# A change to a kernel

A Trainium2 kernel in raw Bass. Each change is traced through the code before it is run; then its result is given, and at the end why.

## The inputs

From the reference program:

~~~python
kernel_name = 'mk_vit_tower_cls_d1_tok_img768_r4_720362'
~~~

The reference program's inputs, by name, type and shape:

~~~text
x: float32 [16, 3, 96, 96]
cls_tok: float32 [1, 1, 192]
L0_tok_W_emb: float32 [768, 192]
L0_tok_b_emb: float32 [192]
L0_tok_pos_embedding: float32 [1, 37, 192]
L0_tok_cls_token: float32 [1, 1, 192]
L0_attn_qkv_w: float32 [576, 192]
L0_attn_out_w: float32 [192, 192]
L0_attn_anchor_q: float32 [1, 12, 192]
L0_attn_w_local: float32 []
L0_attn_w_stride: float32 []
L0_attn_w_global: float32 []
L0_ffn_Wg: float32 [192, 8]
L0_ffn_W1: float32 [8, 192, 768]
L0_ffn_b1: float32 [8, 768]
L0_ffn_W2: float32 [8, 768, 192]
L0_ffn_b2: float32 [8, 192]
~~~

## The kernel

This version passes the check below. Parts that the changes do not touch are left out, as marked.

~~~python
from contextlib import ExitStack
import numpy as np
import concourse.bass as bass
from concourse import mybir
F32 = mybir.dt.float32
F32R = mybir.dt.float32r
I32 = mybir.dt.int32
U32 = mybir.dt.uint32
ALU = mybir.AluOpType
ACT = mybir.ActivationFunctionType
AX = mybir.AxisListType
IMAGES = 16
CH, SIDE, PATCH = 3, 96, 16
GRID = SIDE // PATCH
D = 192
SEQ = GRID * GRID + 2
TOK = IMAGES * SEQ
PER = 3
GTOK = PER * SEQ
GROUPS = -(-IMAGES // PER)
# ... lines 21 to 27 left out
KV = 2 * PER * TW
# ... lines 29 to 31 left out
E, DF = 8, 768
FCH = DF // 128
TOP = 2
SLOTS = 128
REGION = -(-TOK // SLOTS)
EXTRA = (TOP * TOK - 1) // SLOTS
TILES = E + EXTRA
EMPTY = E * REGION
PASS = DF // 2
AHEAD = 4
WARM = 30
HEAD = 128
TAIL = D - HEAD
# ... lines 45 to 51 stand in the diff
NY = 3
SPREAD = 2
BLOCKS = -(-TOK // 128)
SPREAD_BANKS = (0, 1, 2, 3, 7)
EPS_LN = 1e-5
EPS_DEN = 1e-6
ROWS = IMAGES * GRID
def group(g):
    n = min(PER, IMAGES - PER * g)
    return g * GTOK, n * SEQ, n
CONSTS = {
    "ident": (128, 128),
    "band": (GTOK + 1, GTOK),
    "blk": (HALF, HALF),
    "ablk": (HA, HALF),
    "parity": (HALF, 2),
    "pair": (HALF, TW),
    "vmask": (GTOK, 2 * PER),
    "strided": (GTOK, GTOK),
    "tri": (GTOK, E * E),
# ... lines 72 to 78 stand in the diff
    "tile": (1, EXTRA * E),
}
OFF = {}
_at = 0
for _n, (_p, _c) in CONSTS.items():
    OFF[_n] = _at
    _at += _c
LOADED = _at
CONST_COLS = _at + TOK
def constants():
    c = np.zeros((128, CONST_COLS), np.float32)
    def put(name, a):
        p, n = CONSTS[name]
        c[:p, OFF[name]:OFF[name] + n] = a.reshape(p, n)
    put("ident", np.eye(128))
    j, s = np.arange(GTOK)[:, None], np.arange(GTOK)[None, :]
    same = j // SEQ == s // SEQ
    band = same & (j >= s - WIN // 2) & (j < s + WIN - WIN // 2)
    pos = np.arange(GTOK) % SEQ
    padded = np.maximum(0, WIN // 2 - pos) + np.maximum(0, pos + (WIN - WIN // 2) - SEQ)
    put("band", np.concatenate([band, padded[None]], 0))
    h = np.arange(HALF) // HD
    put("blk", h[:, None] == h[None, :])
    put("parity", h[:, None] % 2 == np.arange(2)[None, :])
    put("pair", h[:, None] % 2 == (np.arange(TW) // HD)[None, :])
    put("ablk", (np.arange(HA) // ANCH)[:, None] == h[None, :])
    img = (np.arange(GTOK) // SEQ)[:, None] == np.arange(PER)[None, :]
    strided = img & ((np.arange(GTOK) % SEQ % STRIDE) == 0)[:, None]
    put("vmask", np.stack([strided, img], 1))
    put("strided", same & ((np.arange(GTOK) % SEQ % STRIDE) == 0)[:, None])
    e = np.arange(E)
    put("tri", np.broadcast_to((e[:, None] > e[None, :])[None], (GTOK, E, E)))
# ... lines 111 to 118 stand in the diff
    put("tile", np.broadcast_to(np.arange(EXTRA)[:, None], (EXTRA, E)))
    c[:, LOADED:] = np.arange(TOK)
    return c
def build(nc, x, cls_tok, w_emb, b_emb, pos_emb, cls0, qkv_w, out_w, anchor_q, w_loc, w_str, w_glo,
          wg, w1, b1, w2, b2, consts, out):
    sent = nc.dram_tensor("sent", (EMPTY + 1, SLOTS, ROW), F32).ap()
    sums = [nc.dram_tensor(f"sums{i}", (TOK + SLOTS, D), F32).ap() for i in range(2)]
    halves = nc.dram_tensor("halves", (2, E, DF), F32).ap()
    with ExitStack() as ctx:
        def pool(stack):
            def sb(name, shape, dt=F32):
                return stack.enter_context(nc.sbuf_tensor(name, shape, dt))
            return sb
        def sem(name):
            return ctx.enter_context(nc.semaphore(name))
        psum = ctx.enter_context(nc.psum_tensor("ps", [128, 8, 512], F32))
        ps = [psum[:, i, :] for i in range(8)]
# ... lines 136 to 145 left out
        row = sb("row", [GTOK, GROUPS, TOP, ROW])
        blank = sb("blank", [SLOTS, ROW])
# ... lines 148 to 158 left out
        sel = sb("sel", [GTOK, GROUPS, TOP, E])
        both = sb("both", [GTOK, GROUPS, E])
        run = sb("run", [GTOK, GROUPS + 1, E])
        pick = sb("pick", [GTOK, TOP, E])
        index = sb("index", [GTOK, GROUPS, TOP], U32)
# ... lines 164 to 181 left out
        pairw = sb("pairw", [HALF, 2 * PER, TW])
# ... lines 183 to 188 left out
        xhT = sb("xhT", [HALF + 1, 2, TOK])
# ... lines 190 to 196 left out
        posa = sb("posa", [SEQ, D])
        posb = sb("posb", [SEQ, D])
        xT = sb("xT", [128, KCH, TOK])
# ... lines 200 to 204 left out
        vm = sb("vm", [GTOK, 2, 2, PAIRS, 2 * PER, TW])
        kT = sb("kT", [HALF, 3, 2, GTOK + PER])
# ... lines 207 to 211 left out
        kvb = sb("kvb", [HALF, 2, 2, 2 * PER, TW])
# ... lines 213 to 215 left out
        reca = sb("reca", [HA, 2, 2, PER])
# ... lines 217 to 222 left out
        cT = sb("cT", [E, TOK])
        first = sb("first", [128, GROUPS, D])
        counts = sb("counts", [1, E])
        full = sb("full", [1, E, REGION - 1])
        tiles = sb("tiles", [1, 4, E])
        ge = sb("ge", [1, 2, EXTRA, E])
        tabf = sb("tabf", [1, 2, EXTRA])
        tab = sb("tab", [1, 2, EXTRA], I32)
        xs = sb("xs", [SLOTS, NS, ROW])
        xhi = sb("xhi", [128, 2, 2, SLOTS], F32R)
        xlo = sb("xlo", [128, 2, SLOTS], F32R)
        xend = sb("xend", [END, 2, SLOTS], F32R)
        hid = sb("hid", [SLOTS, DF])
        hidT = sb("hidT", [128, FCH, SLOTS])
        ys = sb("ys", [SLOTS, NY, D])
        token = sb("token", [SLOTS, TOK])
        which = sb("which", [SLOTS, SPREAD])
        hot = sb("hot", [SLOTS, SPREAD, TOK])
# ... lines 241 to 243 left out
        def const(name):
            p, n = CONSTS[name]
            return cst[:p, OFF[name]:OFF[name] + n]
        ident = const("ident")
        blk = const("blk")
        ablk = const("ablk")
        parity = const("parity")
        band = const("band")
        vmask = const("vmask")
        tri = const("tri")
        strided = const("strided")
        before = const("before")
# ... lines 256 to 261 left out
        pos_in = sem("pos_in")
        anc_in = sem("anc_in")
        wv_in = sem("wv_in")
        wg_in = sem("wg_in")
        w1_in = sem("w1_in")
        b1_in = sem("b1_in")
        bias_out = sem("bias_out")
        bias_in = sem("bias_in")
        dup_in = [sem(f"dup_in{i}") for i in range(len(REPEATS))]
        w2_in = sem("w2_in")
# ... lines 272 to 278 stand in the diff
        last_in = [sem(f"last_in{i}") for i in range(2)]
        added = [sem(f"added{i}") for i in range(2)]
        xs_in = [sem(f"xs_in{i}") for i in range(NS)]
        out_done = sem("out_done")
        pe_patch_turned = sem("pe_patch_turned")
        pe_base = sem("pe_base")
        pe_weights_turned = sem("pe_weights_turned")
        pe_embedded = sem("pe_embedded")
        pe_xhat_turned = sem("pe_xhat_turned")
        pe_qk = sem("pe_qk")
# ... lines 289 to 300 left out
        pe_places = sem("pe_places")
# ... lines 302 to 330 left out
        dv_places = sem("dv_places")
# ... lines 332 to 335 left out
        dv_tab = sem("dv_tab")
# ... lines 337 to 354 left out
        ac_x2 = sem("ac_x2")
# ... lines 356 to 384 left out
        gp_row = sem("gp_row")
        block = ctx.enter_context(nc.Block())
        def patches_of(wh, k):
            return xT[:, k, :].rearrange("p (b s) -> p b s", s=SEQ)[:, :, 2:SEQ].rearrange(
# ... lines 389 to 393 left out
        def load_rows(engine, c, i):
            engine.dma_start(ximg[i * IMAGES:(i + 1) * IMAGES, c].rearrange("p y w -> p (y w)"),
                             x.rearrange("b c (i y) w -> c i b (y w)", y=PATCH)[c, i]).then_inc(x_in[c], 16)
        def turned(u):
            return ps[u % 4][:, 0:3 * ROWS].rearrange("p (w i b) -> p w i b", w=3, b=IMAGES)
# ... lines 399 to 402 left out
        def place_bank(g):
            return {DIRECT - 1: ps[2], GROUPS - 1: ps[7]}.get(g, ps[4])
# ... lines 405 to 414 left out
        def store_block(engine, b):
            n = min(128, TOK - 128 * b)
# ... lines 417 to 423 left out
        def _(sp):
# ... lines 425 to 433 left out
            sp.dma_start(posa[1:SEQ, :], pos_emb[0]).then_inc(pos_in, 16)
            sp.dma_start(posb[1:2, :], cls0.rearrange("a b d -> (a b) d")).then_inc(pos_in, 16)
            sp.dma_start(posb[2:SEQ, :], b_emb.partition_broadcast(SEQ - 2)).then_inc(pos_in, 16)
# ... lines 437 to 444 left out
            for e in range(0, E, 2):
                sp.dma_start(w1s[:, e:e + 2, 0], w1[e:e + 2, 0:HEAD].rearrange("e p f -> p e f")).then_inc(w1_in, 16)
                sp.dma_start(w1s[0:TAIL, e:e + 2, 1], w1[e:e + 2, HEAD:D].rearrange("e p f -> p e f")).then_inc(w1_in, 16)
            sp.wait_ge(gp_blank, 1)
            sp.dma_start(sent.rearrange("r p c -> p r c"),
                         blank[:].unsqueeze(1).broadcast_to([SLOTS, EMPTY + 1, ROW])).then_inc(sent_blank, 16)
            sp.dma_start(sums[1][TOK:], blank[:, 0:D]).then_inc(sums_in, 16)
            sp.dma_start(sums[0][0:128 * BLOCKS].rearrange("(b p) c -> p b c", p=128),
                         blank[:, 0:D].unsqueeze(1).broadcast_to([128, BLOCKS, D])).then_inc(sums_zero, 16)
            sp.dma_start(sums[0][128 * BLOCKS:], blank[0:TOK + SLOTS - 128 * BLOCKS, 0:D]).then_inc(sums_zero, 16)
# ... lines 455 to 461 left out
            sp.dma_start(halves[1], b1lo.bitcast(F32)).then_inc(bias_out, 16)
            sp.wait_ge(bias_out, 32)
            sp.dma_start(w1s[TAIL:TAIL + 1, :, 1, :], halves[0:1]).then_inc(bias_in, 16)
            sp.dma_start(w1s[BIAS_LO:END, :, 1, :], halves[1:2]).then_inc(bias_in, 16)
            attention_over(sp)
            sp.dma_start(token[:], consts[:, LOADED:]).then_inc(token_in, 16)
            def repeat_high(e):
                sp.wait_ge(ac_w1_high, e + 1)
                batch = [e in b for b in REPEATS].index(True)
                sp.dma_start(w1hi[TAIL:128, e, 1, :].bitcast(F32), w1hi[0:TAIL, e, 1, :].bitcast(F32)).then_inc(dup_in[batch], 16)
# ... lines 472 to 478 stand in the diff
                    source = sent[j * REGION]
                else:
                    place_of = sp.value_load(tab[0:1, 1, j - E:j - E + 1], min_val=0, max_val=EMPTY)
                    source = sent[bass.ds(place_of, 1)].rearrange("r p c -> (r p) c")
                sp.dma_start(xs[:, j % NS, :], source).then_inc(xs_in[j % NS], 16)
            for j in range(3):
                load_tile(j)
            for e in REPEATS[1]:
                repeat_high(e)
            for j in range(3, NS):
                load_tile(j)
            for g in range(GROUPS):
                t0, n, _ = group(g)
                sp.wait_ge(dv_first, g + 1)
                sp.dma_start(sums[1][t0:t0 + n, :], first[0:n, g, :]).then_inc(sums_in, 16)
            for e in range(AHEAD, E):
                load_w2(e)
            for e in REPEATS[2]:
                repeat_high(e)
            sp.wait_ge(dv_tab, 1)
            for j in range(NS, TILES):
                sp.wait_ge(pe_tile_turned, j - NS + 1)
                sp.wait_ge(added[(j - NS) % 2], scatters_done(j - NS))
                load_tile(j)
            for j in (TILES - SPREAD - 2, TILES - SPREAD - 1):
                table = j % 2
                sp.wait_ge(added[table], scatters_done(j))
                sp.dma_start(before_last[table][:, 0:BLOCKS - 1],
                             sums[table][0:128 * (BLOCKS - 1)].rearrange("(b p) c -> p b c", p=128)).then_inc(last_in[table], 16)
                sp.dma_start(before_last[table][0:TOK - 128 * (BLOCKS - 1), BLOCKS - 1],
                             sums[table][128 * (BLOCKS - 1):TOK]).then_inc(last_in[table], 16)
            for b in range(0, BLOCKS, 2):
                store_block(sp, b)
            sp.wait_ge(out_done, 16 * BLOCKS)
        @block.tensor
        def _(pe):
            def hold_clock(bank, count):
                for _ in range(count):
                    pe.matmul(bank[:, 0:128], ones[:, 0:128], ones[:, 0:128], start=True, stop=True)
            pe.wait_ge(dv_one, 1)
            hold_clock(ps[4], WARM)
# ... lines 520 to 548 left out
            for k in range(KCH):
                turn_patches(k)
                if k == 1:
                    hold_clock(ps[4], 10)
                if k >= 2:
                    first_parts(k - 2)
                if k == 3:
                    hold_clock(ps[4], 4)
# ... lines 557 to 559 left out
            for k, part in enumerate((posa, posb)):
                last = pe.matmul(ps[5][0:GTOK, 0:D], const("repeat"), part[:], start=(k == 0), stop=(k == 1))
# ... lines 562 to 606 left out
            hold_clock(ps[1], 2)
            xhat_turn(0)
            hold_clock(ps[1], 2)
# ... lines 610 to 637 left out
            def outputs(g, i):
# ... lines 639 to 653 left out
                for kind in range(2):
                    for b in range(imgs):
                        cols = slice(b * SEQ, (b + 1) * SEQ)
                        for r in range(PAIRS):
                            rows = slice(TW * r, TW * (r + 1))
                            last = pe.matmul(ps[7][rows, i * GTOK + b * SEQ:i * GTOK + (b + 1) * SEQ],
                                             kvb[rows, g % 2, i, kind * PER + b, :], qx[rows, g % 2, kind, i, cols],
# ... lines 661 to 674 left out
            def turn_keys(g):
                t0, n, imgs = group(g)
                pe.wait_ge(ac_v, g + 1)
                for i in range(2):
                    keys = ktok[0:n, g % KS, i * HALF:(i + 1) * HALF]
                    c = i * (GTOK + PER)
                    pe.transpose(ps[3][0:HALF, c:c + n], keys, ident[0:n, 0:n])
                    last = pe.matmul(ps[3][0:HALF, c + n:c + n + imgs], keys, vmask[0:n, PER:PER + imgs], start=True, stop=True)
                last.then_inc(pe_keys_turned, 1)
            def turn_queries(g):
# ... lines 685 to 693 left out
                if g == 0:
                    pe.wait_ge(ac_keys_turned, 2)
                    hold_clock(ps[3], 3)
# ... lines 697 to 703 left out
            def through_anchors(g):
# ... lines 705 to 716 left out
                for i in range(2):
                    last = pe.matmul(ps[0][0:HA, 256 + i * PER:256 + i * PER + imgs], aq[:, i, :], kT[:, g % 3, i, n:n + imgs],
# ... lines 719 to 731 left out
            def scores(g, i):
                t0, n, _ = group(g)
                if i == 0:
# ... lines 735 to 738 left out
                    if g >= 4:
                        pe.wait_ge(dv_places, g - 3)
# ... lines 741 to 756 left out
            def x2_turn(g):
                t0, n, _ = group(g)
                pe.wait_ge(ac_x2, g + 1)
# ... lines 760 to 764 left out
                for i in range(2):
                    last = pe.transpose(x2_bank(g)[0:HALF, i * GTOK:i * GTOK + n],
                                        row[0:n, g, 0, i * HALF:(i + 1) * HALF], ident[0:n, 0:n])
# ... lines 768 to 775 left out
            def places(g):
# ... lines 777 to 782 left out
                else:
                    pe.wait_ge(dv_windows, 2 * min(g + 4, GROUPS))
                    if g >= 1:
                        pe.wait_ge(dv_places, g)
                pe.matmul(place_bank(g)[0:n, 0:E], before[0:n, 0:n], both[0:n, g, :], start=True, stop=False)
                pe.matmul(place_bank(g)[0:n, 0:E], ones[0:GTOK, 0:n], run[:, g, :], start=False, stop=True).then_inc(pe_places, 1)
# ... lines 789 to 798 left out
            def output_biases(gs):
# ... lines 800 to 802 left out
                pe.wait_ge(dv_places, GROUPS)
# ... lines 804 to 807 left out
            for t in range(GROUPS + 5):
                if t == 3:
                    pe.wait_ge(wg_in, 32)
                if GROUPS < t <= GROUPS + 2:
                    hold_clock(ps[3], 2)
# ... lines 813 to 815 left out
                if t == 2:
                    hold_clock(ps[5], 4)
# ... lines 818 to 822 left out
                if t == GROUPS + 2:
                    pe.wait_ge(ac_keys_turned, GROUPS)
                    hold_clock(ps[3], 4)
# ... lines 826 to 829 left out
                if t == GROUPS + 1:
                    hold_clock(ps[3], 2)
                if t == 3:
                    pe.wait_ge(ac_keys_turned, 3)
                    hold_clock(ps[3], 4)
# ... lines 835 to 844 left out
                if GROUPS <= t < GROUPS + 3:
                    hold_clock(ps[3], 2)
                if t == GROUPS + 3:
                    hold_clock(ps[3], 2)
                    pe.wait_ge(dv_h2, GROUPS - 1)
                    project_out(GROUPS - 1)
                    hold_clock(ps[3], 3)
                    x2_turn(GROUPS - 2)
                    hold_clock(ps[3], 1)
# ... lines 854 to 861 left out
                if t == GROUPS + 2:
                    hold_clock(ps[3], 4)
                if t == 3:
                    hold_clock(ps[3], 6)
# ... lines 866 to 869 left out
                if GROUPS <= t < GROUPS + 2:
                    hold_clock(ps[3], 2)
# ... lines 872 to 875 left out
                if t == GROUPS + 3:
                    hold_clock(ps[3], 3)
# ... lines 878 to 886 left out
            hold_clock(ps[3], 3)
# ... lines 888 to 891 left out
            pe.wait_ge(gp_own, 1)
            hold_clock(ps[3], 7)
            experts[0] = pe.value_load(own[0:1, 0:1], min_val=0, max_val=E - 1)
            turn_combine(range(4))
            hold_clock(ps[3], 7)
            experts[1] = pe.value_load(own[0:1, 1:2], min_val=0, max_val=E - 1)
            output_biases(range(2))
            hold_clock(ps[3], 3)
            output_biases(range(2, 4))
            hold_clock(ps[3], 2)
# ... lines 902 to 908 stand in the diff
            hold_clock(ps[3], 4)
            def turn_tokens(j):
                pe.wait_ge(xs_in[j % NS], 16 * (j // NS + 1))
                if j >= 2:
                    pe.wait_ge(dv_x_low, j - 1)
                pe.transpose(ps[j % 2][:, 0:SLOTS], xs[:, j % NS, 0:HEAD], ident)
                pe.transpose(ps[j % 2][:, SLOTS:2 * SLOTS],
                             xs[:, j % NS, HEAD:WIDE],
                             ident).then_inc(pe_tile_turned, 1)
            def of_expert(weights, expert):
                return weights[:, bass.ds(expert, 1)].rearrange("p e f -> p (e f)")
            def hidden(j, expert):
                pe.wait_ge(ac_x_high, j + 1)
                pe.wait_ge(dv_x_low, j + 1)
                for c in range(2):
# ... lines 924 to 931 left out
                    for n, (xx, ww) in enumerate(products):
# ... lines 933 to 955 left out
            def spread(j, blocks):
# ... lines 957 to 959 left out
                for b in blocks:
                    bank = SPREAD_BANKS[b]
                    n = min(128, TOK - 128 * b)
# ... lines 963 to 969 left out
            hold_clock(ps[3], 3)
            pe.wait_ge(bias_in, 32)
            for j in range(TILES + 1):
                if j < E:
                    pe.wait_ge(ac_w1_high, j + 1)
                    pe.wait_ge(dv_w1_low, j + 1)
                    for batch, repeated in enumerate(REPEATS):
# ... lines 977 to 980 left out
                elif j < TILES:
                    if j == E:
                        pe.wait_ge(dv_tab, 1)
                    experts[j] = pe.value_load(tab[0:1, 0, j - E:j - E + 1], min_val=0, max_val=E - 1)
# ... lines 985 to 1004 left out
        def _(ve):
            links = [0]
            def link(ins):
                links[0] += 1
                ins.then_inc(dv, 1)
                ve.wait_ge(dv, links[0])
            ve.memset(ones[:], 1.0).then_inc(dv_one, 1)
            ve.memset(posb[0:1, :], 0.0).then_inc(dv_posb_zero, 1)
            ve.memset(xT[:].rearrange("p k (b s) -> p k b s", s=SEQ)[:, :, :, 0:2], 0.0).then_inc(dv_class_zero, 1)
# ... lines 1014 to 1018 left out
            def anchor_features():
# ... lines 1020 to 1022 left out
                ve.scalar_tensor_tensor(anc[3][:], anc[0][:], 0.0, anc[2][:], ALU.max, ALU.add).then_inc(dv_anchors, 1)
# ... lines 1024 to 1031 left out
            def blend_from_largest():
                ve.wait_ge(wv_in, 48)
                link(ve.tensor_reduce(wv[:, 3:4], wv[:, 0:3], AX.X, ALU.max))
                ve.tensor_scalar(wvn[:, 0:3], wv[:, 0:3], wv[:, 3:4], None, ALU.subtract).then_inc(dv_band_diff, 1)
            def blend():
                ve.wait_ge(ac_band_exp, 1)
                link(ve.tensor_reduce(wv[:, 3:4], wv[:, 0:3], AX.X, ALU.add))
                link(ve.reciprocal(wvn[:, 3:4], wv[:, 3:4]))
                link(ve.tensor_scalar(wvn[:, 0:3], wv[:, 0:3], wvn[:, 3:4], None, ALU.mult))
            def blend_masks():
                ve.tensor_scalar(bandw[:], band[0:GTOK, :], wvn[:, 0:1], None, ALU.mult)
                for kind in range(2):
                    link(ve.tensor_scalar(pairw[:, kind * PER:(kind + 1) * PER, :],
                                          const("pair").unsqueeze(1).broadcast_to([HALF, PER, TW]),
                                          wvn[0:HALF, kind + 1:kind + 2], None, ALU.mult))
# ... lines 1047 to 1050 left out
            def embedded(g):
                n = group(g)[1]
                ve.wait_ge(pe_embedded, g + 1)
                ve.tensor_tensor(h[0:n, g, :], ps[6 + g % 2][0:n, 0:D], hbase[0:n, :], ALU.add).then_inc(dv_embedded, 1)
# ... lines 1055 to 1067 left out
            def scaled_queries(g):
                t0, n, _ = group(g)
                ve.tensor_tensor(prod[0:n, 2, :], qtok[0:n, g % KS, :], aqs[0:n, :], ALU.mult).then_inc(dv, 1)
                links[0] += 1
                ve.wait_ge(pe_key_sums, g + 1)
                ve.tensor_tensor(prod[0:n, 0:2, :], ps[4][0:n, 0:2 * D].rearrange("p (a c) -> p a c", a=2),
                                 qtok[0:n, g % KS, :].unsqueeze(1).broadcast_to([n, 2, D]), ALU.mult).then_inc(dv_key_sums, 1)
                ve.wait_ge(dv, links[0])
                ve.wait_ge(dv_key_sums, g + 1)
                link(ve.tensor_reduce(den[0:n], prod[0:n].rearrange("p a (h d) -> p a h d", d=HD), AX.X, ALU.add))
# ... lines 1078 to 1081 left out
                ve.tensor_tensor(qsc[0:n, g % 2].rearrange("p a (h d) -> p a h d", d=HD),
                                 qtok[0:n, g % KS, :].rearrange("p (h d) -> p h d", d=HD).unsqueeze(1).broadcast_to([n, 3, HEADS, HD]),
                                 den[0:n].unsqueeze(3).broadcast_to([n, 3, HEADS, HD]), ALU.mult).then_inc(dv_queries, 1)
            def over_anchors(g):
# ... lines 1086 to 1088 left out
                link(ve.tensor_scalar(r, ps[0][0:HA, 256:256 + 2 * PER].rearrange("p (i b) -> p i b", i=2)[:, :, 0:imgs],
# ... lines 1090 to 1093 left out
                ve.tensor_tensor(qas[:, g % 2, :, 0:n].rearrange("p i (b s) -> p i b s", s=SEQ),
                                 halves_of(ps[0][0:HA, 0:2 * GTOK], n).rearrange("p i (b s) -> p i b s", s=SEQ),
                                 r.unsqueeze(3).broadcast_to([HA, 2, imgs, SEQ]), ALU.mult).then_inc(dv_anchored, 1)
            def own_blocks(g):
# ... lines 1098 to 1100 left out
                ve.tensor_tensor(kvb[:, g % 2].rearrange("p i k c -> p i (k c)"),
                                 ps[5][0:HALF, 0:2 * KV].rearrange("p (i c) -> p i c", i=2),
                                 pairw[:].rearrange("p k c -> p (k c)").unsqueeze(1).broadcast_to([HALF, 2, KV]),
                                 ALU.mult).then_inc(dv_keys_values, 1)
            def windows(g, i):
                t0, n, _ = group(g)
                ve.wait_ge(pe_scores, 2 * g + i + 1)
                ve.tensor_tensor(at[0:n, g % 2, HH * i:HH * (i + 1), 0:n].rearrange("p (r a) s -> p r a s", a=2),
                                 psum[0:n, 4:7, 0:2 * n].rearrange("p r (a s) -> p r a s", a=2),
                                 bandw[0:n, 0:n].unsqueeze(1).unsqueeze(1).broadcast_to([n, PAIRS, 2, n]),
                                 ALU.mult).then_inc(dv_windows, 1)
            def residual(g):
                t0, n, _ = group(g)
                ve.wait_ge(pe_projected, g + 1)
                ve.tensor_tensor(h[0:n, g, :], ps[0][0:n, 0:D], h[0:n, g, :], ALU.add).then_inc(dv_h2, 1)
# ... lines 1116 to 1122 left out
            def take_places(g):
                n = group(g)[1]
                ve.wait_ge(pe_places, g + 1)
                ve.tensor_copy(slot[0:n, g, :], ps[4][0:n, 0:E]).then_inc(dv_places, 1)
                ve.wait_ge(dv_places, g + 1)
            def route(g, found):
# ... lines 1129 to 1137 left out
                link(ve.tensor_tensor(sel[0:n, g], topi[0:n, g, 0:TOP].unsqueeze(2).broadcast_to([n, TOP, E]),
                                      const("order")[0:n, :].unsqueeze(1).broadcast_to([n, TOP, E]), ALU.is_equal))
                ve.tensor_tensor(both[0:n, g, :], sel[0:n, g, 0, :], sel[0:n, g, 1, :], ALU.add).then_inc(dv_both, 1)
                ve.wait_ge(dv_both, 2 * g + 1)
                ve.tensor_tensor(run[:, g + 1, :], run[:, g, :], both[:, g, :], ALU.add).then_inc(dv_both, 1)
                ve.wait_ge(dv_both, 2 * g + 2)
            def route_kept(g):
                route(g, logit[0:group(g)[1], g, :])
            def route_direct(g):
                ve.wait_ge(pe_logits, g + 1)
                route(g, x2_bank(g)[0:group(g)[1], 256:256 + E])
            def shares(g):
                n = group(g)[1]
# ... lines 1151 to 1157 stand in the diff
                choose = ve.tensor_tensor(pick[0:n], sel[0:n, g], placed.unsqueeze(1).broadcast_to([n, TOP, E]), ALU.mult)
                if g >= DIRECT - 1:
                    choose.then_inc(dv_places, 1)
                    ve.wait_ge(dv_places, g + 1)
                else:
# ... lines 1163 to 1168 stand in the diff
                ve.wait_ge(pe_places, g + 1)
                send(g, place_bank(g)[0:group(g)[1], 0:E])
            def combine(g):
                n = group(g)[1]
                link(ve.tensor_scalar(part[0:n], sel[0:n, g, 0, :], row[0:n, g, 0, WIDE:WIDE + 1], None, ALU.mult))
                ve.scalar_tensor_tensor(comb[0:n, g, :], sel[0:n, g, 1, :], row[0:n, g, 1, WIDE:WIDE + 1], part[0:n],
                                        ALU.mult, ALU.add).then_inc(dv_combine, 1)
                ve.wait_ge(dv_combine, g + 1)
            ve.wait_ge(gp_route_zero, 3)
            ve.wait_ge(consts_in, 16)
            ve.wait_ge(gp_ktok_one, 1)
            patches_over(ve)
            for t in range(GROUPS + 5):
# ... lines 1182 to 1197 left out
                if t == GROUPS + 2:
                    shares(DIRECT - 1)
                    send_direct(DIRECT - 1)
# ... lines 1201 to 1208 left out
                if t == GROUPS + 3:
                    shares(DIRECT)
                    send_direct(DIRECT)
# ... lines 1212 to 1222 left out
                    combine(1)
                if t < GROUPS:
                    features(t)
                if 1 <= t < GROUPS - 3:
                    embedded(t + 3)
                if t == 0:
                    blend()
                    embedded(2)
                if t == 0:
                    embedded(3)
# ... lines 1233 to 1240 stand in the diff
            link(ve.tensor_scalar(xend[TAIL:BIAS_LO], ones[TAIL:BIAS_LO, 0:2].unsqueeze(2).broadcast_to([BIAS_LO - TAIL, 2, SLOTS]),
                                  0.0, None, ALU.mult))
            for r in (TAIL, BIAS_LO):
                link(ve.tensor_copy(xend[r:r + 1], ones[r:r + 1, 0:2].unsqueeze(2).broadcast_to([1, 2, SLOTS])))
            def weights_low(e):
                ve.wait_ge(ac_w1_high, e + 1)
                ve.tensor_tensor(w1lo[:, e, 0], w1s[:, e, 0], w1hi[:, e, 0].bitcast(F32), ALU.subtract)
                ve.tensor_tensor(w1lo[0:TAIL, e, 1], w1s[0:TAIL, e, 1], w1hi[0:TAIL, e, 1].bitcast(F32),
                                 ALU.subtract).then_inc(dv_w1_low, 1)
            ve.wait_ge(pe_counts, 1)
            ve.tensor_copy(counts[:], ps[0][0:1, 0:E]).then_inc(dv_count, 1)
            ve.wait_ge(dv_count, 1)
# ... lines 1253 to 1274 stand in the diff
                    ve.wait_ge(pe_hidden, 2 * (j - 1))
                ve.tensor_tensor(xlo[:, j % 2, :], ps[j % 2][:, 0:SLOTS], xhi[:, j % 2, 0].bitcast(F32), ALU.subtract)
                ve.tensor_tensor(xhi[TAIL:128, j % 2, 1, :], ps[j % 2][TAIL:128, SLOTS:2 * SLOTS],
                                 xhi[TAIL:128, j % 2, 1].bitcast(F32), ALU.subtract).then_inc(dv_x_low, 1)
            def one_hot(j):
                s = j - (TILES - SPREAD)
                if s == 0:
                    ve.wait_ge(token_in, 16)
                ve.wait_ge(pe_tile_turned, j + 1)
                link(ve.tensor_copy(which[:, s:s + 1], xs[:, j % NS, WIDE + 1:].bitcast(U32)))
# ... lines 1285 to 1287 left out
            for g in range(GROUPS):
                t0, n, _ = group(g)
                ve.wait_ge(pe_out_bias, 2 * (g // 2) + 2)
                ve.tensor_tensor(first[0:n, g, :], ps[(6, 7, 4)[g // 2]][0:n, (g % 2) * 256:(g % 2) * 256 + D],
                                 h[0:n, g, :], ALU.add).then_inc(dv_first, 1)
            for j in range(TILES):
                ve.wait_ge(pe_hidden, 2 * j + 2)
                if j >= 1:
                    ve.wait_ge(pe_hidden_turned, 2 * j)
                ve.tensor_scalar(hid[:, PASS:DF], ps[3][:, 0:PASS], 0.0, None, ALU.max).then_inc(dv_hidden, 1)
                if j + 2 < TILES:
                    tokens_low(j + 2)
                ve.wait_ge(pe_hidden_turned, 2 * j + 2)
                if j >= 1:
                    ve.wait_ge(pe_answers, j)
# ... lines 1303 to 1308 stand in the diff
            ve.wait_ge(last_in[1], 32)
            ve.tensor_tensor(both_tables[:, 0:BLOCKS - 1], before_last[0][:, 0:BLOCKS - 1], before_last[1][:, 0:BLOCKS - 1],
                             ALU.add).then_inc(dv_tables, 1)
            n = TOK - 128 * (BLOCKS - 1)
            ve.tensor_tensor(both_tables[0:n, BLOCKS - 1], before_last[0][0:n, BLOCKS - 1], before_last[1][0:n, BLOCKS - 1],
                             ALU.add).then_inc(dv_tables, 1)
            ve.wait_ge(dv_tables, 2)
            for b, bank in enumerate(SPREAD_BANKS):
                n = min(128, TOK - 128 * b)
                ve.wait_ge(pe_spread, b + 1)
                ve.tensor_tensor(final[0:n, b, :], ps[bank][0:n, 0:D], both_tables[0:n, b, :], ALU.add).then_inc(dv_final, 1)
        @block.scalar
        def _(ac):
# ... lines 1322 to 1341 left out
            def root(g, layer):
# ... lines 1343 to 1353 left out
                dst, done = (xn[0:n, g, :], ac_xhat) if layer == 0 else (row[0:n, g, 0, 0:D], ac_x2)
# ... lines 1355 to 1418 left out
            def combine_out(c):
                lo, hi = 4 * c * GTOK, (4 * GTOK, TOK)[c]
                ac.wait_ge(pe_combine_turned, c + 1)
                ac.activation(cT[:, lo:hi], ps[5][0:E, 0:hi - lo], ACT.Copy).then_inc(ac_combine_turned, 1)
            def weights_high(e):
                ac.activation(w1hi[:, e, 0], w1s[:, e, 0], ACT.Copy)
                ac.activation(w1hi[0:TAIL, e, 1], w1s[0:TAIL, e, 1], ACT.Copy).then_inc(ac_w1_high, 1)
            for t in range(GROUPS + 5):
                if 0 <= t - 1 < GROUPS:
# ... lines 1428 to 1431 left out
                    ac.activation(kT[:, (t - 1) % 3, :, 0:n + imgs],
                                  ps[3][0:HALF, 0:2 * (GTOK + PER)].rearrange("p (i t) -> p i t", i=2)[:, :, 0:n + imgs], ACT.Copy).then_inc(ac_keys_turned, 1)
# ... lines 1434 to 1443 left out
                if t == GROUPS + 3:
# ... lines 1445 to 1452 left out
                    weights_high(0)
# ... lines 1454 to 1485 left out
                if t >= GROUPS + 3:
                    weights_high(t - GROUPS - 2)
            combine_out(0)
            weights_high(3)
            combine_out(1)
            weights_high(4)
            def tokens_high(j):
                ac.wait_ge(pe_tile_turned, j + 1)
                if j >= 2:
                    ac.wait_ge(pe_hidden, 2 * (j - 1))
                ac.activation(xhi[:, j % 2], ps[j % 2][:, 0:2 * SLOTS].rearrange("p (i t) -> p i t", i=2), ACT.Copy)
                ac.activation(xend[0:TAIL, j % 2, :], ps[j % 2][0:TAIL, SLOTS:2 * SLOTS], ACT.Copy).then_inc(ac_x_high, 1)
            def weigh(j):
                ac.wait_ge(pe_answers, j + 1)
                if j >= NY:
# ... lines 1501 to 1507 stand in the diff
                ac.wait_ge(pe_hidden, 2 * j + 1)
                if j >= 1:
                    ac.wait_ge(pe_hidden_turned, 2 * j - 1)
                ac.activation(hid[:, 0:PASS], ps[2][:, 0:PASS], ACT.Relu).then_inc(ac_hidden, 1)
                if j >= 1:
# ... lines 1513 to 1520 stand in the diff
                ac.activation(hidT[:, 0:3, :].rearrange("p k t -> p (k t)"), ps[4][:, 0:PASS], ACT.Copy).then_inc(ac_hidden_turned, 1)
            weigh(TILES - 1)
            for b in range(1, BLOCKS, 2):
                store_block(ac, b)
        @block.gpsimd
        def _(po):
            linked = {}
            for k, w in enumerate((w_loc, w_str, w_glo)):
                po.dma_start(wv[:, k:k + 1], w.partition_broadcast(GTOK)).then_inc(wv_in, 16)
            for i in range(2):
                po.dma_start(anc[0][:, i, :], anchor_q.rearrange("o a (b d) -> (o a b) d", d=HD)[i * HA:(i + 1) * HA, :]).then_inc(anc_in, 16)
            def link(ins, signal=gp):
                linked[id(signal)] = linked.get(id(signal), 0) + 1
                ins.then_inc(signal, 1)
                po.wait_ge(signal, linked[id(signal)])
            po.wait_ge(dv_anchors, 2)
            po.wait_ge(consts_in, 16)
            for i in range(2):
                link(po.tensor_tensor(aqT[:, i], anc[3][:, i, :].unsqueeze(1).broadcast_to([HA, HH, HD]),
                                      ablk.rearrange("p (a d) -> p a d", d=HD), ALU.mult), gp_anchors)
            link(po.memset(qktok[96:GTOK + 1], 1.0), gp_ktok_one)
            link(po.memset(blank[:, 0:WIDE + 1], 0.0))
            link(po.tensor_copy(blank[:, WIDE + 1:ROW].bitcast(U32), const("number")[:, GROUPS:GROUPS + 1]), gp_blank)
            link(po.tensor_copy(own[:], const("expert")), gp_own)
# ... lines 1545 to 1550 stand in the diff
            po.wait_ge(b1_in, 32)
            link(po.tensor_copy(b1hi, b1s[:]), gp_bias_split)
            link(po.tensor_tensor(b1lo, b1s[:], b1hi.bitcast(F32), ALU.subtract), gp_bias_split)
            def copy_row(g):
                n = group(g)[1]
# ... lines 1556 to 1561 stand in the diff
                for k in range(TOP):
# ... lines 1563 to 1569 stand in the diff
                if g >= 4:
                    copy_row(g - 4)
                po.wait_ge(ac_v, g + 1)
                if g >= 2:
                    po.wait_ge(pe_keys_values, g - 1)
                for i in range(2):
                    v = vtok[0:n, g % 3, i * HALF:(i + 1) * HALF].rearrange("p (r c) -> p r c", c=TW)
                    link(po.tensor_tensor(vm[0:n, g % 2, i], v.unsqueeze(2).broadcast_to([n, PAIRS, 2 * PER, TW]),
                                          vmask[0:n, :].unsqueeze(1).unsqueeze(3).broadcast_to([n, PAIRS, 2 * PER, TW]),
                                          ALU.mult), gp_masked_values)
                if g == 0:
                    turning_over(po)
                    embedding_over(po)
                    link(po.memset(vexp[:], 0.0), gp_vexp_zero)
                if g >= 2:
                    po.wait_ge(pe_heads, g - 1)
                for a in range(2):
                    link(po.tensor_copy(
                        vexp[0:n, g % 2].rearrange("p (r a) c -> p r a c", a=2)[:, :, a, a * HD:(a + 1) * HD],
                        vtok[0:n, g % 3].rearrange("p (r c) -> p r c", c=TW)[:, :, a * HD:(a + 1) * HD]), gp_head_values)
            po.wait_ge(sent_blank, 16)
            copy_row(2)
            scatter(0)
            copy_row(3)
            scatter(1)
# ... lines 1595 to 1603 stand in the diff
                if j == 1:
                    po.wait_ge(sums_in, 16 * (GROUPS + 1))
                if j >= 2:
                    po.wait_ge(added[j % 2], scatters_done(j - 2))
                po.indirect_dma_start(sums[j % 2], bass.IndirectOffsetOnAxis(ap=xs[:, j % NS, WIDE + 1:].bitcast(U32), axis=0),
                                      ys[:, j % NY, :], None, compute_op=ALU.add).then_inc(added[j % 2], 16)
            po.wait_ge(added[(TILES - SPREAD - 2) % 2], scatters_done(TILES - SPREAD - 2))
            po.wait_ge(added[(TILES - SPREAD - 1) % 2], scatters_done(TILES - SPREAD - 1))
_INS = ["x", "cls_tok", "L0_tok_W_emb", "L0_tok_b_emb", "L0_tok_pos_embedding", "L0_tok_cls_token",
        "L0_attn_qkv_w", "L0_attn_out_w", "L0_attn_anchor_q", "L0_attn_w_local", "L0_attn_w_stride",
        "L0_attn_w_global", "L0_ffn_Wg", "L0_ffn_W1", "L0_ffn_b1", "L0_ffn_W2", "L0_ffn_b2"]
def kernel(**inputs):
# ... lines 1616 to 1619 left out
    for name in _INS:
        a = np.ascontiguousarray(inputs[name])
# ... lines 1622 to 1625 left out
    args.append(nc.dram_tensor("out", (IMAGES, SEQ, D), F32, kind="ExternalOutput").ap())
# ... lines 1627 to 1629 left out
~~~

## The check

Each version is built for the chip and then run in the instruction-level simulator with its race detector on. The run must end, and the outputs must be finite and agree with the reference within bounds. A version can fail by a data race, a semaphore race, a deadlock, NaN or inf, wrong values, a read of memory that it has not written, or a refusal by the build. The simulator fills memory that was never written with NaN and refuses most reads of bytes that still belong to an earlier tile. The race detector takes semaphore waits and drains, with what follows from them, as order. Queue order serves between TensorE's matmuls and transposes, except in the row-tile case below; on another engine it does not order a compute instruction's write after an earlier compute instruction's read, whatever the distance. It also counts as data races, when nothing orders them, two engines on one PSUM bank and 32-partition quadrant, reads included; two matmuls from different row tiles of one tiling mode into one bank and quadrant; and two Pool instructions in which different Q7 cores both read or both write the same 16 partitions, the cores being counted from each operand's start partition. A wait on an engine's compute instruction covers its earlier compute instructions. Most reads of SBUF or PSUM bytes last written under another tensor's name are refused, padding included.

## Change 1, to the kernel above

~~~diff
--- before.py
+++ after.py
@@ -45,7 +45,10 @@
 WIDE = D + TAIL
 ROW = WIDE + 2
 DIRECT = GROUPS - 3
-REPEATS = ((0, 1, 2), (3, 4, 5), (6, 7))
+REPEATS = ((0, 1, 2), (3, 4), (5, 6, 7))
+LAST = GROUPS - 1
+SECOND = 64
+SENT_LAST = SECOND + (IMAGES - PER * LAST) * SEQ
 BIAS_LO = 96
 END = BIAS_LO + 1
 NS = 6
@@ -72,7 +75,7 @@
     "order": (GTOK, E),
     "before": (GTOK, GTOK),
     "region": (1, E),
-    "number": (128, GROUPS + 1),
+    "number": (128, GROUPS + 2),
     "repeat": (SEQ, GTOK),
     "expert": (1, E),
     "full": (1, E * (REGION - 1)),
@@ -111,8 +114,10 @@
     put("order", np.broadcast_to(e, (GTOK, E)))
     put("before", j < s)
     put("region", e * REGION * SLOTS)
-    put("number", np.concatenate([np.arange(128)[:, None] + np.arange(GROUPS) * GTOK,
-                                  np.arange(128)[:, None] + TOK], 1))
+    p = np.arange(128)
+    twice = np.where(p < group(LAST)[1], p, np.where((p >= SECOND) & (p < SENT_LAST), p - SECOND, p + GTOK)) + LAST * GTOK
+    put("number", np.concatenate([p[:, None] + np.arange(LAST) * GTOK, twice[:, None], p[:, None] + TOK,
+                                  p[:, None] + EMPTY * SLOTS], 1))
     put("repeat", np.arange(SEQ)[:, None] == (np.arange(GTOK) % SEQ)[None, :])
     put("expert", e)
     put("full", e[:, None] * REGION * SLOTS + np.arange(1, REGION)[None, :] * SLOTS)
@@ -272,7 +277,9 @@
         w2_late = sem("w2_late")
         sent_blank = sem("sent_blank")
         sent_in = sem("sent_in")
-        sent_late = [sem(f"sent_late{i}") for i in range(4)]
+        sent_late = [sem(f"sent_late{i}") for i in range(3)]
+        dv_last_row = sem("dv_last_row")
+        gp_last_blank = sem("gp_last_blank")
         sums_in = sem("sums_in")
         sums_zero = sem("sums_zero")
         token_in = sem("token_in")
@@ -472,7 +479,7 @@
             for e in REPEATS[0]:
                 repeat_high(e)
             sp.wait_ge(sent_in, 16 * TOP * (GROUPS - 2))
-            for i in range(4):
+            for i in range(3):
                 sp.wait_ge(sent_late[i], 16)
             def load_tile(j):
                 if j < E:
@@ -902,7 +909,7 @@
             turn_combine(range(4, GROUPS))
             hold_clock(ps[3], 4)
             output_biases((4,))
-            hold_clock(ps[3], 3)
+            hold_clock(ps[3], 2)
             output_biases((5,))
             hold_clock(ps[3], 2)
             pe.wait_ge(sent_late[-1], 16)
@@ -1151,7 +1158,8 @@
                 ve.wait_ge(ac_weight_exp, g + 1)
                 link(ve.tensor_scalar(share[0:n, g, 1:2], share[0:n, g, 0:1], 1.0, None, ALU.add))
                 link(ve.reciprocal(row[0:n, g, 0, WIDE:WIDE + 1], share[0:n, g, 1:2]))
-                ve.wait_ge(gp_row, g + 1)
+                if g < LAST:
+                    ve.wait_ge(gp_row, g + 1)
                 link(ve.tensor_tensor(row[0:n, g, 1, WIDE:WIDE + 1], row[0:n, g, 0, WIDE:WIDE + 1], share[0:n, g, 0:1], ALU.mult))
             def send(g, placed):
                 n = group(g)[1]
@@ -1163,6 +1171,21 @@
                     link(choose)
                 with nc.allow_low_precision(reason="row numbers: whole, one term of each sum is not zero"):
                     ve.tensor_reduce(index[0:n, g, :], pick[0:n], AX.X, ALU.add).then_inc(dv_row, 1)
+            def copy_last():
+                n = group(LAST)[1]
+                ve.wait_ge(ac_x2, LAST + 1)
+                ve.tensor_copy(row[0:n, LAST, 0, D:WIDE], row[0:n, LAST, 0, HEAD:D]).then_inc(dv_last_row, 1)
+                ve.tensor_copy(row[SECOND:SENT_LAST, LAST, 0, 0:D], row[0:n, LAST, 0, 0:D]).then_inc(dv_last_row, 1)
+                ve.tensor_copy(row[SECOND:SENT_LAST, LAST, 0, D:WIDE], row[0:n, LAST, 0, HEAD:D]).then_inc(dv_last_row, 1)
+            def send_last(placed):
+                n = group(LAST)[1]
+                ve.tensor_copy(row[SECOND:SENT_LAST, LAST, 0, WIDE:WIDE + 1], row[0:n, LAST, 1, WIDE:WIDE + 1]).then_inc(dv_last_row, 1)
+                ve.wait_ge(pe_places, LAST + 1)
+                ve.tensor_tensor(pick[0:n], sel[0:n, LAST], placed.unsqueeze(1).broadcast_to([n, TOP, E]), ALU.mult).then_inc(dv_places, 1)
+                ve.wait_ge(dv_places, LAST + 1)
+                with nc.allow_low_precision(reason="row numbers: whole, one term of each sum is not zero"):
+                    for k, r in enumerate((0, SECOND)):
+                        ve.tensor_reduce(index[r:r + n, LAST, 0:1], pick[0:n, k:k + 1], AX.X, ALU.add).then_inc(dv_last_row, 1)
             def send_kept(g):
                 send(g, slot[0:group(g)[1], g, :])
             def send_direct(g):
@@ -1233,8 +1256,9 @@
             shares(GROUPS - 2)
             send_direct(GROUPS - 2)
             route_direct(GROUPS - 1)
+            copy_last()
             shares(GROUPS - 1)
-            send_direct(GROUPS - 1)
+            send_last(place_bank(LAST)[0:group(LAST)[1], 0:E])
             for g in range(DIRECT - 1, GROUPS):
                 combine(g)
             attention_over(ve)
@@ -1253,22 +1277,25 @@
             weights_low(0)
             weights_low(1)
             count, start, end, rest = (tiles[:, k, :] for k in range(4))
-            link(ve.tensor_tensor(full[:], counts[:].unsqueeze(2).broadcast_to([1, E, REGION - 1]),
-                                  const("full").rearrange("p (e r) -> p e r", e=E), ALU.is_gt))
-            link(ve.tensor_reduce(count, full[:], AX.X, ALU.add))
-            link(ve.tensor_tensor(ge[:, 0, 0:E, :], count.unsqueeze(1).broadcast_to([1, E, E]),
-                                  tri[0:1].rearrange("p (a b) -> p a b", a=E), ALU.mult))
-            link(ve.tensor_reduce(start, ge[:, 0, 0:E, :], AX.X, ALU.add))
-            link(ve.tensor_tensor(end, start, count, ALU.add))
-            link(ve.tensor_scalar(rest, count, -1.0, float(REGION), ALU.mult, ALU.add))
             number = const("tile").rearrange("p (j e) -> p j e", e=E)
-            link(ve.tensor_tensor(ge[:, 0], number, end.unsqueeze(1).broadcast_to([1, EXTRA, E]), ALU.is_ge))
-            link(ve.tensor_tensor(ge[:, 1], ge[:, 0], rest.unsqueeze(1).broadcast_to([1, EXTRA, E]), ALU.mult))
-            link(ve.tensor_reduce(tabf[:], ge[:], AX.X, ALU.add))
-            link(ve.tensor_tensor(tabf[:, 1, :], tabf[:, 1, :], number[:, :, 0], ALU.add))
-            link(ve.tensor_scalar(tabf[:, 0, :], tabf[:, 0, :], float(E - 1), None, ALU.min))
-            link(ve.tensor_scalar(tabf[:, 1, :], tabf[:, 1, :], 1.0, float(EMPTY), ALU.add, ALU.min))
-            ve.tensor_copy(tab[:], tabf[:]).then_inc(dv_tab, 1)
+            def full_tiles():
+                link(ve.tensor_tensor(full[:], counts[:].unsqueeze(2).broadcast_to([1, E, REGION - 1]),
+                                      const("full").rearrange("p (e r) -> p e r", e=E), ALU.is_gt))
+                link(ve.tensor_reduce(count, full[:], AX.X, ALU.add))
+                link(ve.tensor_tensor(ge[:, 0, 0:E, :], count.unsqueeze(1).broadcast_to([1, E, E]),
+                                      tri[0:1].rearrange("p (a b) -> p a b", a=E), ALU.mult))
+                link(ve.tensor_reduce(start, ge[:, 0, 0:E, :], AX.X, ALU.add))
+            def ends_passed():
+                link(ve.tensor_tensor(end, start, count, ALU.add))
+                link(ve.tensor_scalar(rest, count, -1.0, float(REGION), ALU.mult, ALU.add))
+                link(ve.tensor_tensor(ge[:, 0], number, end.unsqueeze(1).broadcast_to([1, EXTRA, E]), ALU.is_ge))
+            def experts_and_places():
+                link(ve.tensor_tensor(ge[:, 1], ge[:, 0], rest.unsqueeze(1).broadcast_to([1, EXTRA, E]), ALU.mult))
+                link(ve.tensor_reduce(tabf[:], ge[:], AX.X, ALU.add))
+                link(ve.tensor_tensor(tabf[:, 1, :], tabf[:, 1, :], number[:, :, 0], ALU.add))
+                link(ve.tensor_scalar(tabf[:, 0, :], tabf[:, 0, :], float(E - 1), None, ALU.min))
+                link(ve.tensor_scalar(tabf[:, 1, :], tabf[:, 1, :], 1.0, float(EMPTY), ALU.add, ALU.min))
+                ve.tensor_copy(tab[:], tabf[:]).then_inc(dv_tab, 1)
             def tokens_low(j):
                 ve.wait_ge(ac_x_high, j + 1)
                 if j >= 2:
@@ -1303,6 +1330,12 @@
                 ve.tensor_copy(hidT[:, 3:6, :].rearrange("p k t -> p (k t)"), ps[5][:, 0:PASS]).then_inc(dv_hidden_turned, 1)
                 if j + 2 < E:
                     weights_low(j + 2)
+                if j == 2:
+                    full_tiles()
+                if j == 3:
+                    ends_passed()
+                if j == 4:
+                    experts_and_places()
                 if TILES - SPREAD <= j + 1 < TILES:
                     one_hot(j + 1)
             ve.wait_ge(last_in[0], 32)
@@ -1501,7 +1534,6 @@
                     ac.wait_ge(added[(j - NY) % 2], scatters_done(j - NY))
                 ac.activation(ys[:, j % NY, :], ps[6 + j % 2][:, 0:D], ACT.Copy,
                               scale=xs[:, j % NS, WIDE:WIDE + 1]).then_inc(ac_answers, 1)
-            weights_high(5)
             tokens_high(0)
             tokens_high(1)
             for j in range(TILES):
@@ -1513,8 +1545,8 @@
                     weigh(j - 1)
                 if j + 2 < TILES:
                     tokens_high(j + 2)
-                if j + 6 < E:
-                    weights_high(j + 6)
+                if j + 5 < E:
+                    weights_high(j + 5)
                 ac.wait_ge(pe_hidden_turned, 2 * j + 1)
                 if j >= 1:
                     ac.wait_ge(pe_answers, j)
@@ -1545,6 +1577,8 @@
             for g in range(GROUPS):
                 link(po.tensor_copy(row[:, g, :, WIDE + 1].bitcast(U32),
                                     const("number")[0:GTOK, g:g + 1].broadcast_to([GTOK, TOP])))
+            link(po.memset(row[:, LAST, 0, 0:WIDE + 1], 0.0), gp_last_blank)
+            link(po.tensor_copy(index[:, LAST, 0:1], const("number")[0:GTOK, GROUPS + 1:GROUPS + 2]), gp_last_blank)
             link(po.memset(both[:], 0.0), gp_route_zero)
             link(po.memset(run[:, 0, :], 0.0), gp_route_zero)
             link(po.tensor_copy(run[0:1, 0, :], const("region")), gp_route_zero)
@@ -1556,6 +1590,11 @@
                 po.wait_ge(ac_x2, g + 1)
                 link(po.tensor_copy(row[0:n, g, :, D:WIDE], row[0:n, g, 0, HEAD:D].unsqueeze(1).broadcast_to([n, TOP, TAIL])))
                 link(po.tensor_copy(row[0:n, g, 1, 0:D], row[0:n, g, 0, 0:D]), gp_row)
+            def scatter_last():
+                po.wait_ge(dv_last_row, 6)
+                po.indirect_dma_start(sent.rearrange("r p c -> (r p) c"),
+                                      bass.IndirectOffsetOnAxis(ap=index[0:SENT_LAST, LAST, 0:1], axis=0),
+                                      row[0:SENT_LAST, LAST, 0, :], None).then_inc(sent_late[TOP], 16)
             def scatter(g):
                 n = group(g)[1]
                 po.wait_ge(dv_row, g + 1)
@@ -1563,7 +1602,7 @@
                     po.indirect_dma_start(sent.rearrange("r p c -> (r p) c"),
                                           bass.IndirectOffsetOnAxis(ap=index[0:n, g, k:k + 1], axis=0),
                                           row[0:n, g, k, :],
-                                          None).then_inc(sent_in if g < GROUPS - 2 else sent_late[TOP * (g - GROUPS + 2) + k], 16)
+                                          None).then_inc(sent_in if g < GROUPS - 2 else sent_late[k], 16)
             patches_over(po)
             for g in range(GROUPS):
                 t0, n, imgs = group(g)
@@ -1595,9 +1634,8 @@
             scatter(2)
             copy_row(4)
             scatter(3)
-            copy_row(5)
             scatter(4)
-            scatter(5)
+            scatter_last()
             po.wait_ge(sums_zero, 32)
             for j in range(TILES - SPREAD):
                 po.wait_ge(ac_answers, j + 1)
~~~

### Trace

1. The hunks in order.
   - `REPEATS` is regrouped, and `LAST`, `SECOND` and `SENT_LAST` are added.
   - `number` gains a column and its data change.
   - `sent_late` shrinks from 4 semaphores to 3; `dv_last_row` and `gp_last_blank` are new.
   - The SP wait loop runs over 3. PE issues one fewer `hold_clock` on ps[3].
   - `shares` skips the `gp_row` wait for group 5. VE gains `copy_last` and `send_last` (`row`, `index`, `pick`).
   - The table chain (`full`, `tiles`, `ge`, `tabf`, `tab`, `dv_tab`) moves into the VE tile loop at j = 2, 3, 4.
   - ACT moves `weights_high(5)` into its loop, with offset +5.
   - Pool blanks `row[:, LAST, 0]` and `index[:, LAST, 0:1]`; `scatter_last` replaces `copy_row(5)` and `scatter(5)`.

2. Constants. SEQ = 38, TOK = 608, GTOK = 114, GROUPS = 6, DIRECT = 3 and LAST = 5. `group(5)` = (570, 38, 1), so SENT_LAST = 102. REGION = 5, E = 8, EXTRA = 1215 // 128 = 9, TILES = 17, EMPTY = 40, NS = 6. `number` is 5 + 1 + 1 + 1 = 8 columns, matching GROUPS + 2. `blank` still reads column 6, which is p + TOK.

3. Do the semaphore counts of the last scatter agree? `copy_last` increments `dv_last_row` three times, `send_last` once and then twice in its loop, giving 6. `po.wait_ge(dv_last_row, 6)` matches. Groups 0 to 3 give `sent_in` 8 × 16 = 128 = 16·TOP·4. Group 4 takes `sent_late[0]` and `[1]`, and the last scatter takes `sent_late[2]`. The counts are consistent.

4. Are the new VE operands legal and written first? `row[64:102, 5, 0, ...]` is 38 partitions starting at 64, inside 114. The sources are `row[0:38]`, after `ac_x2` reaches 6. `row[0:n, 5, 1, WIDE]` is written under a `link` in `shares` before `send_last` copies it. Rows 38 to 63 come from the Pool memset, and their indices from `number` column 7, 5158 to 5183, inside 5248 rows of `sent`. The Pool writes precede the third `gp_route_zero`, which VE awaits before its group loop. `pick` is rewritten after the links of `route_direct(5)`, which cover the reduce of group 4. This part holds.

5. Which token numbers do rows 38 to 63 carry? `twice` gives p + 114 + 570, or 722 to 747. `sums` has TOK + SLOTS = 736 rows. An empty tile scattered by Pool would then use indices 736 to 747, past the table. This needs an EMPTY tile among tiles 8 to 14, that is, fewer than 7 real extra tiles, which depends on the drawn counts. It is a real suspicion of an out-of-bounds access, but it can arise at tile 8 at the earliest.

6. ACT weights. `weights_high(5)`, `(6)` and `(7)` now run at j = 0, 1, 2. SP's `repeat_high` for 5, 6, 7 waits `ac_w1_high` ≥ 6, 7, 8. ACT reaches j = 2 with tiles up to 4, which are loaded before this. SP's repeats of batch 1, experts 3 and 4, need `ac_w1_high` ≥ 5, met by `weights_high(4)` before the tile loop. No cycle forms here; the lines of PE's batch wait are left out.

7. Who needs `dv_tab`, and when does it now arrive? SP loads tiles 0 to 2, then `for j in range(3, NS)`, tiles 3 to 5. It then does `sp.wait_ge(dv_tab, 1)` and only afterwards `for j in range(NS, TILES)`, starting with tile 6. The only printed increment is the last line of `experts_and_places`, called on VE at `if j == 4`.

8. VE's loop by hand.
   - j = 0: the hidden part, then `if j + 2 < TILES: tokens_low(j + 2)` is `tokens_low(2)`. Tile 2 is loaded.
   - j = 2: `tokens_low(4)`, then at the bottom `full_tiles()`. Tile 4 is loaded.
   - j = 3: `tokens_low(5)`, then `ends_passed()`. Tile 5 is loaded.
   - j = 4: `tokens_low(6)` comes in the middle of the body, before the `hidT` copy and before `if j == 4: experts_and_places()`.

9. Can `tokens_low(6)` complete? It waits `ac_x_high` ≥ 7. ACT's `tokens_high(6)` gives the seventh increment after `ac.wait_ge(pe_tile_turned, 7)`. PE's `turn_tokens(6)` does `pe.wait_ge(xs_in[0], 16 * 2)`. Slot 0 has received 16 from tile 0; the other 16 come from `load_tile(6)`. That DMA stands behind `sp.wait_ge(dv_tab, 1)` on SP. `dv_tab` stands behind `tokens_low(6)` on VE. The cycle is VE → ACT → PE → SP → VE.

10. Does anything break the cycle? `load_tile` itself reads `tab` only for j ≥ E, so tile 6 has no data need for the table, but SP's explicit wait precedes it and is untouched by the diff. No printed line on ACT or Pool loads `xs`. Before the change, the chain ran ahead of the VE tile loop, so `dv_tab` rose in time. Each engine waits in its own instruction order, so no timing avoids the cycle.

11. Is anything met sooner? The `hold_clock` reduction and the column shift of `number` only change timing and offsets by one fp32. The out-of-bounds scatter of step 5 needs tile 8 or later, which is never loaded once SP stalls before tile 6. The table chain split is ordered by its links: `count`, `start`, `end` and `ge` are consumed after waits on `dv`.

12. Weighing. The certain fault is the wait cycle at VE's j = 4, holding on every schedule. The possible fault is the token numbers 736 to 747, reached only afterwards. The forecast is a deadlock: VE waits in `tokens_low(6)` for a tile that SP will not load until VE signals `dv_tab`.

Verdict before the run: it deadlocks (chance of passing: 2 in 100).

### Result

The version deadlocked.

~~~text
DeadlockException: Deadlock detected!
simulate(): machine quiescent with 5 timeline(s) still parked — deadlock:
  Core 0: PE waits for SP, SP waits for DVE, DVE waits for ACT, ACT waits for PE.
  Core 0: PE is stuck at I-1929 (EventSemaphore, just before kernel.py:921): xs_in0 (Sem135) is 16 and must be >= 32. SP I-150 (DMACopy, kernel.py:490) would add 16, but comes 1 instruction after I-149, where SP is stuck; 1 more instruction would add to it.
  Core 0: SP is stuck at I-149 (EventSemaphore, just before kernel.py:490): dv_tab (Sem195) is 0 and must be >= 1. DVE I-3975 (TensorCopy, kernel.py:1298) would add 1, but comes 12 instructions after I-3956, where DVE is stuck.
  Core 0: DVE is stuck at I-3956 (EventSemaphore, just before kernel.py:1303): ac_x_high (Sem230) is 6 and must be >= 7. ACT I-4536 (Activation, kernel.py:1530) would add 1, but comes 2 instructions after I-4534, where ACT is stuck; 10 more instructions would add to it.
  Core 0: ACT is stuck at I-4534 (EventSemaphore, just before kernel.py:1529): pe_tile_turned (Sem164) is 6 and must be >= 7. PE I-1931 (Matmult, kernel.py:922) would add 1, but comes 2 instructions after I-1929, where PE is stuck; 10 more instructions would add to it.
  Core 0: PL is stuck at I-4897 (EventSemaphore, just before kernel.py:1646): ac_answers (Sem233) is 4 and must be >= 5. ACT I-4545 (Activation, kernel.py:1535) would add 1, but comes 8 instructions after I-4534, where ACT is stuck; 12 more instructions would add to it.
~~~

## Trying a fix

Step 9 found the cycle: `xs_in0` stays at 16 of 32 because SP awaits `dv_tab` before tile 6. A repair needs that wait only at tile E = 8, the first to read `tab`. Step 5's hidden slip, numbers 736 to 747 beyond 736 `sums` rows, needs p + TOK.

~~~diff
--- before.py
+++ after.py
@@ -116,5 +116,5 @@
     put("region", e * REGION * SLOTS)
     p = np.arange(128)
-    twice = np.where(p < group(LAST)[1], p, np.where((p >= SECOND) & (p < SENT_LAST), p - SECOND, p + GTOK)) + LAST * GTOK
+    twice = np.where(p < group(LAST)[1], p, np.where((p >= SECOND) & (p < SENT_LAST), p - SECOND, p + TOK - LAST * GTOK)) + LAST * GTOK
     put("number", np.concatenate([p[:, None] + np.arange(LAST) * GTOK, twice[:, None], p[:, None] + TOK,
                                   p[:, None] + EMPTY * SLOTS], 1))
@@ -503,6 +503,7 @@
             for e in REPEATS[2]:
                 repeat_high(e)
-            sp.wait_ge(dv_tab, 1)
             for j in range(NS, TILES):
+                if j == E:
+                    sp.wait_ge(dv_tab, 1)
                 sp.wait_ge(pe_tile_turned, j - NS + 1)
                 sp.wait_ge(added[(j - NS) % 2], scatters_done(j - NS))
~~~

Tiles 6 and 7 load without the table, so VE can finish `tokens_low(6)` and signal `dv_tab` at j = 4; SP and PE still wait before their first `value_load` of `tab`. Filler rows 38 to 63 now carry 646 to 671, the numbers `blank` gives those slots, within `sums` and without repeats. The remaining risk is PE's left-out loop order around tile 8, and later code that the deadlock kept from running; a pass is likely. Chance of passing: 84 in 100.

The patched version passed the check.

The run confirms the cure of the wait cycle; the patched version was not run on a chip. No order is added, and no part of the change is given up. Running `experts_and_places()` at j = 3 would also break the cycle, but would undo part of the change's staggering. The `twice` hunk was not run alone, so the pass does not show that the drawn counts needed it.

## Why change 1 failed

The rule comes from the code and the messages: a wait blocks everything behind it on its engine, so a ring in which each increment lies behind another wait cannot open. Before the change, the table chain ran ahead of VE's tile loop and needed no tile 6.

A chip would hang too; the Trainium skill's page "Debugging Trainium Hangs" lists unsatisfiable semaphore waits as a cause.

The trace in hindsight. The forecast was right. Steps 7 to 10 decided it, and they hold. Step 1 is loose on one point: the `hold_clock` call stays, and its count falls from 3 to 2, so PE issues one matmul fewer.

Step 5's second fault is real arithmetic, and numbers 722 to 735 would also repeat those of slots 114 to 127 in the empty tile. This version never reaches it, because the deadlock comes first. With the cycle gone, it would depend on the drawn counts, and the only try mended both. In the patched version these rows no longer leave `sums`. Step 6 left PE's batch wait open because its lines are left out; PE did get as far as the wait for tile 6, so the batch wait was not the first stop.

To carry over. When work that ends in a semaphore increment moves later on its engine, list every wait on that semaphore that needs this increment and check that no wait that now stands ahead of the increment depends, directly or through other engines, on what stands behind those waits. Include waiters that stand ahead of work which does not need the moved result.
